# Two attention layers, two batch-normalised sign-weight convolutions and a whitening projection

A Trainium2 kernel in raw Bass, and a series of changes to it. Each change is traced through the code, then its result is given.

The kernel is written with explicit semaphores, one instruction stream per engine. Eight attention units (`ITERS`, four image pairs in each of two layers) run software-pipelined: the tensor engine projects, scores and mixes, the scalar engine evacuates PSUM and takes exponentials, the vector engine finds maxima, cuts operands into bf16 parts and adds the shortcut, and GpSimd computes remainders. Afterwards come two batch-normalised 3x3 convolutions with sign weights, then a Gram matrix, a small elimination on the vector engine and a final matmul per quarter. The eight PSUM banks are reused by hand under several names, and counted semaphores such as `qk_mm`, `x_out` and `lo_out` order every hand-over.

## The kernel

This version passes the check below.

~~~python
from contextlib import ExitStack
import concourse.bass as bass
import numpy as np
from concourse import mybir
F32 = mybir.dt.float32
F16 = mybir.dt.float16
BF16 = mybir.dt.bfloat16
U32 = mybir.dt.uint32
ALU = mybir.AluOpType
ACT = mybir.ActivationFunctionType
AX = mybir.AxisListType
P = 128
B, C, H, W = 8, 64, 16, 16
G = 2
PAIRS = B // G
N = H * W
CH = N // P
FREE = PAIRS * N
LAYERS = 2
ITERS = LAYERS * PAIRS
CQ = C // 8
CV = C // 2
PARTS = ((0, 0), (0, 1), (1, 0), (1, 1), (0, 2), (2, 0), (1, 2), (2, 1))
SPLIT = 3
DEPTH = 4
TAPS = 9
WP = W + 2
IMG = (H + 2) * WP
HALF = 512
Q = 4
CJ = C // Q
NTOT = B * N
BN_EPS = 1e-5
WARM = (4, 15, 2, 14, 3, 15)
WARM_START = (8, 4, 4, 4)
WARM_ATTENTION = 4
FP16_ROOM = 128.0
(P_BQ0, P_BK0, P_BQ1, P_BK1, P_GAMMA, P_BO, P_BV0, P_BV1, P_BNG0, P_BNB0, P_BNG1, P_BNB1,
 P_BIAS3, P_MQ1, P_MQ2, P_MK1, P_MK2) = range(17)
P_W3 = 17
P_COLS = P_W3 + Q * Q
K_ID = 0
K_MH = K_ID + P
K_FIRST = K_MH + 1
K_AVG = K_FIRST
K_DIF = K_AVG + P
K_REP = K_DIF + P
K_ONES = K_REP + Q * P
K_MASKJ = K_ONES + P
K_MASKF = K_MASKJ + C
K_HOT = K_MASKF + P
K_EPSN = K_HOT + Q
K_COLS = K_EPSN + C + 1
SHIFTS = SPLIT * G * CH
A_Q0, A_K0, A_V0, A_O0, A_Q1, A_K1, A_V1 = (P * n for n in range(7))
A_COLS = 7 * P
def constants():
    part = np.arange(P)
    same_c = part[:, None] % C == part[None, :] % C
    same_g = part[:, None] // C == part[None, :] // C
    k = np.zeros((P, K_COLS), np.float32)
    k[:, K_ID:K_ID + P] = np.eye(P)
    k[:, K_AVG:K_AVG + P] = 0.5 * same_c
    k[:, K_DIF:K_DIF + P] = np.where(same_c, np.where(same_g, 0.5, -0.5), 0)
    for q in range(Q):
        k[:C, K_REP + q * P:K_REP + (q + 1) * P] = (
            (part[:C, None] // CJ == q) & (part[:C, None] % CJ == part[None, :] % CJ))
    k[:, K_ONES:K_ONES + P] = 1.0 / (P * C * TAPS)
    k[:, K_MASKJ:K_MASKJ + C] = part[:, None] % CJ == part[None, :C] % CJ
    k[:, K_MASKF:K_MASKF + P] = same_g & (part[:, None] % CJ == part[None, :] % CJ)
    k[:, K_HOT:K_HOT + Q] = (part[:, None] % C) // CJ == np.arange(Q)
    k[:C, K_EPSN:K_EPSN + C] = BN_EPS * NTOT * np.eye(C)
    k[:, K_MH] = -0.5
    return k
def selectors():
    rows = np.arange(SHIFTS)[:, None, None] % (G * CH)
    return np.broadcast_to(rows == np.arange(G * CH)[None, :, None], (SHIFTS, G * CH, P)).astype(np.float32)
def build(nc, x, attn_w, params, consts, select, conv_w, out):
    with ExitStack() as ctx:
        def sb(name, shape, dt=F32):
            return ctx.enter_context(nc.sbuf_tensor(name, shape, dt))
        def sem(name):
            return ctx.enter_context(nc.semaphore(name))
        xs = [sb(f"x{n}", [P, FREE]) for n in range(LAYERS + 1)]
        aw = sb("aw", [P, A_COLS])
        prm = sb("prm", [P, P_COLS])
        kst = sb("kst", [P, K_COLS])
        sel = sb("sel", [SHIFTS, G * CH, P])
        cw = [sb(f"cw{n}", [P, TAPS, C]) for n in range(2)]
        wv0 = sb("wv0", [P, P])
        const0 = sb("const0", [P, 1])
        proj = sb("proj", [P, 2, 2, N])
        cut1 = sb("cut1", [P, 2, N], BF16)
        rest = sb("rest", [P, 2, N])
        cut2 = sb("cut2", [P, 2, N], BF16)
        qk = sb("qk", [P, DEPTH, 2, N], BF16)
        vt = sb("vt", [P, 2, CH, P])
        negmax = sb("negmax", [P, 2, G * CH])
        junk = sb("junk", [P, G * CH, N], BF16)
        total = sb("total", [P, 2, G * CH])
        lntot = sb("lntot", [P, 2, G * CH])
        shift = sb("shift", [P, G * CH])
        shift_r = sb("shift_r", [P, G * CH])
        shift_p = sb("shift_p", [P, 2, SPLIT, G * CH], BF16)
        shift_t = sb("shift_t", [SHIFTS, 2, P], BF16)
        sel16 = sb("sel16", [SHIFTS, G * CH, P], BF16)
        probs = sb("probs", [P, 2, G, CH, N])
        ident16 = sb("ident16", [P, P], BF16)
        stats = [sb(f"stats{n}", [P, 6 * k]) for n, k in ((0, PAIRS), (1, PAIRS), (2, 1))]
        mv = [sb(f"mv{n}", [P, 2]) for n in range(3)]
        comb = [sb(f"comb{n}", [P, 3]) for n in range(2)]
        pre = sb("pre", [P, 1])
        var = [sb(f"var{n}", [P, 1]) for n in range(2)]
        rstd = [sb(f"rstd{n}", [P, 1]) for n in range(2)]
        bn_s = [sb(f"bn_s{n}", [P, 1]) for n in range(2)]
        bn_b = [sb(f"bn_b{n}", [P, 1]) for n in range(2)]
        bn_t = [sb(f"bn_t{n}", [P, 8]) for n in range(2)]
        sign = [sb(f"sign{n}", [P, TAPS, C]) for n in range(2)]
        taps = [sb(f"taps{n}", [P, TAPS, C], BF16) for n in range(2)]
        wabs = [sb(f"wabs{n}", [P, 1]) for n in range(2)]
        emean = sb("emean", [P, 2])
        act32 = sb("act32", [P, FREE])
        conv_in = [[sb(f"conv_in{n}{g}", [P, PAIRS, H + 2, WP], F16) for g in range(G)] for n in range(2)]
        xc = sb("xc", [P, FREE])
        yc = sb("yc", [P, FREE])
        warm = sb("warm", [P, HALF], BF16)
        yt = sb("yt", [P, FREE // P, G, C + 1])
        gmask = sb("gmask", [C, Q, CJ])
        cov = sb("cov", [C, Q + 1])
        dmean = sb("dmean", [P, 1])
        means = sb("means", [P, Q])
        dd = sb("dd", [P, Q, Q])
        own = sb("own", [P, Q])
        bias3 = sb("bias3", [P, 1])
        tt = sb("tt", [P, Q, 2 * Q])
        upd = sb("upd", [P, Q, 2 * Q])
        inv = sb("inv", [P, Q - 1])
        dpiv = sb("dpiv", [P, 1])
        piv = sb("piv", [P, 1])
        prod = sb("prod", [P, Q, Q])
        coef = sb("coef", [P, Q])
        placed = sb("placed", [P, G, Q, CJ])
        final_w = sb("final_w", [P, G, Q, CJ])
        res = sb("res", [P, FREE])
        banks = [ctx.enter_context(nc.psum_tensor(f"bank{n}", [P, HALF], F32)) for n in range(8)]
        pb_qk, pb_v, pb_pv = banks[0], banks[1], banks[3]
        pb_shift = pb_v[:].bitcast(BF16)[:, 4 * P:5 * P]
        pb_s, pb_t = [banks[n] for n in (2, 4, 5)], banks[6:8]
        pb_conv = [[banks[n] for n in ns] for ns in ((0, 1, 4, 5), (6, 7, 2, 0))]
        pb_small = banks[3]
        pb_e = banks[2]
        pb_yt = banks[4:6]
        pb_gram = banks[1]
        pb_out = pb_conv[1]
        pb_warm = banks[6]
        pb_mean = banks[7]
        R_COL = 8
        D_COL = R_COL + Q * (Q + 1)
        x_in = [sem(f"x_in{n}") for n in range(PAIRS)]
        qk0_in, vo0_in, aw1_in = sem("qk0_in"), sem("vo0_in"), sem("aw1_in")
        prm_in, id_in, sel_in, kst_in = sem("prm_in"), sem("id_in"), sem("sel_in"), sem("kst_in")
        cw_in = [sem(f"cw_in{n}") for n in range(2)]
        pads_set = sem("pads_set")
        wv0_mm, wv0_set, const0_set = sem("wv0_mm"), sem("wv0_set"), sem("const0_set")
        qk_mm, qk_out = sem("qk_mm"), sem("qk_out")
        v_mm, v_out = sem("v_mm"), sem("v_out")
        s_mm, max_out = sem("s_mm"), sem("max_out")
        parts_out = sem("parts_out")
        total_out, ln_out, shift_out = sem("total_out"), sem("ln_out"), sem("shift_out")
        rows_mm, rows_out = sem("rows_mm"), sem("rows_out")
        id16_set, sel_set = sem("id16_set"), sem("sel_set")
        pow2_out = sem("pow2_out")
        cut_out, rest_out = sem("cut_out"), sem("rest_out")
        t_mm, exp_out = sem("t_mm"), sem("exp_out")
        pv_mm, x_out = sem("pv_mm"), sem("x_out")
        dve_step, w3_set = sem("dve_step"), sem("w3_set")
        sign_out, taps_out = sem("sign_out"), sem("taps_out")
        wabs_out, e_mm = sem("wabs_out"), sem("e_mm")
        bn_v = sem("bn_v")
        comb_mm = sem("comb_mm")
        var_out, rstd_out, bn_out = sem("var_out"), sem("rstd_out"), sem("bn_out")
        act_out, hi0_out, hi1_out, lo_out = sem("act_out"), sem("hi0_out"), sem("hi1_out"), sem("lo_out")
        conv_mm = sem("conv_mm")
        yc_out = sem("yc_out")
        yt_mm, yt_out = sem("yt_mm"), sem("yt_out")
        gram_mm, cov_out, rep_mm = sem("gram_mm"), sem("cov_out"), sem("rep_mm")
        piv_in, piv_out = sem("piv_in"), sem("piv_out")
        fw_out, fin_mm, stored = sem("fw_out"), sem("fin_mm"), sem("stored")
        bias_mm, bias_out = sem("bias_mm"), sem("bias_out")
        res_act, res_dve = sem("res_act"), sem("res_dve")
        ones_set, dmean_out, warm_set = sem("ones_set"), sem("dmean_out"), sem("warm_set")
        block = ctx.enter_context(nc.Block())
        def x_of(i):
            lay, b = divmod(i, PAIRS)
            return xs[lay][:, b * N:(b + 1) * N]
        def wait_x(eng, i):
            if i < PAIRS:
                eng.wait_ge(x_in[i], 16)
            else:
                eng.wait_ge(x_out, i - PAIRS + 1)
        def lanes(g):
            return slice(g * C, (g + 1) * C)
        def quarter(q):
            return slice(q * N, (q + 1) * N)
        def padded(t, rows, q):
            return t[rows, q, 1:H + 1, 1:W + 1]
        def img(ap):
            return ap.rearrange("p (r w) -> p r w", r=H)
        @block.sync
        def _(sp):
            sp.dma_start(xs[0][:, quarter(0)], x[:, quarter(0)]).then_inc(x_in[0], 16)
            sp.dma_start(prm[:], params).then_inc(prm_in, 16)
            sp.dma_start(aw[:, A_V0:A_Q1], attn_w[:, A_V0:A_Q1]).then_inc(vo0_in, 16)
            sp.dma_start(xs[0][:, quarter(1)], x[:, quarter(1)]).then_inc(x_in[1], 16)
            sp.dma_start(kst[:, 0:K_FIRST], consts[:, 0:K_FIRST]).then_inc(id_in, 16)
            sp.dma_start(sel[:], select).then_inc(sel_in, 16)
            for b in range(2, PAIRS):
                sp.dma_start(xs[0][:, quarter(b)], x[:, quarter(b)]).then_inc(x_in[b], 16)
            sp.dma_start(aw[:, A_Q1:], attn_w[:, A_Q1:]).then_inc(aw1_in, 16)
            for n in range(2):
                sp.dma_start(cw[n][:], conv_w[n].rearrange("p (t c) -> p t c", t=TAPS)).then_inc(cw_in[n], 16)
            sp.dma_start(kst[:, K_FIRST:], consts[:, K_FIRST:]).then_inc(kst_in, 16)
            for k in range(PAIRS):
                sp.wait_ge((res_act, res_dve)[k % 2], k // 2 + 1)
                sp.dma_start(out[:, quarter(k)], res[:, quarter(k)]).then_inc(stored, 16)
            sp.wait_ge(stored, 16 * PAIRS)
        @block.gpsimd
        def _(pool):
            zeroed = [t[:].rearrange("p b r w -> p (b r w)").bitcast(U32) for t in conv_in[0] + conv_in[1]]
            nc.gpsimd.memset(yt[:, :, :, C:C + 1], 1.0).then_inc(ones_set, 1)
            for i in range(ITERS):
                pool.wait_ge(cut_out, 2 * i + 2)
                if i >= 1:
                    pool.wait_ge(parts_out, i)
                nc.gpsimd.tensor_tensor(rest[:], proj[:, i % 2], cut1[:], ALU.subtract).then_inc(rest_out, 1)
                if i < len(zeroed):
                    nc.gpsimd.memset(zeroed[i], 0).then_inc(pads_set, 1)
            for n in range(2):
                pool.wait_ge(sign_out, n + 1)
                pool.wait_ge(pow2_out, n + 1)
                nc.gpsimd.tensor_scalar(taps[n][:], sign[n][:], bn_t[n][:, 2:3], 1.0,
                                        ALU.mult, ALU.mult).then_inc(taps_out, 1)
            pool.wait_ge(id_in, 16)
            mh = kst[:, K_MH:K_MH + 1]
            for n in range(2):
                pool.wait_ge(var_out, n + 1)
                nc.gpsimd.tensor_tensor(rstd[n][:], var[n][:], mh, ALU.pow).then_inc(rstd_out, 1)
            pool.wait_ge(piv_in, 1)
            nc.gpsimd.tensor_tensor(piv[:], dpiv[:], mh, ALU.pow).then_inc(piv_out, 1)
        @block.scalar
        def _(act):
            act.dma_start(aw[:, A_Q0:A_V0], attn_w[:, A_Q0:A_V0]).then_inc(qk0_in, 16)
            nc.scalar.preload_act_table_set("natural_log_exp_and_others")
            act.wait_ge(prm_in, 16)
            def value_weights():
                act.wait_ge(wv0_mm, 1)
                nc.scalar.activation(wv0[:], pb_e[:, 0:P], ACT.Identity,
                                     scale=prm[:, P_GAMMA:P_GAMMA + 1]).then_inc(wv0_set, 1)
            def project_out(i):
                act.wait_ge(qk_mm, i + 1)
                if i >= 2:
                    act.wait_ge(parts_out, i - 1)
                bq, bk = (P_BQ0, P_BK0) if i < PAIRS else (P_BQ1, P_BK1)
                for o, bias in enumerate((bq, bk)):
                    nc.scalar.activation(proj[:, i % 2, o, :], pb_qk[:, o * N:(o + 1) * N], ACT.Identity,
                                         bias=prm[:, bias:bias + 1]).then_inc(qk_out, 1)
            def totals(i, g):
                if i >= 2:
                    act.wait_ge(shift_out, i - 1)
                act.wait_ge(max_out, 2 * i + g + 1)
                for t in range(CH):
                    n = g * CH + t
                    nc.scalar.activation(junk[:, n, :], pb_s[(2 * i + g) % 3][:, t * N:(t + 1) * N], ACT.Exp,
                                         bias=negmax[:, i % 2, n:n + 1],
                                         accum_out=total[:, i % 2, n:n + 1]).then_inc(total_out, 1)
                if g == 1:
                    act.wait_ge(total_out, 4 * i + 4)
                    nc.scalar.activation(lntot[:, i % 2, :], total[:, i % 2, :], ACT.Ln).then_inc(ln_out, 1)
            def exps(i):
                if i >= 2:
                    act.wait_ge(pv_mm, i - 1)
                for g in range(G):
                    act.wait_ge(t_mm, 2 * i + g + 1)
                    nc.scalar.activation(probs[:, i % 2, g], pb_t[g][:].rearrange("p (t n) -> p t n", t=CH),
                                         ACT.Exp).then_inc(exp_out, 1)
            def values_out(i):
                act.wait_ge(v_mm, i + 1)
                if i >= 2:
                    act.wait_ge(pv_mm, i - 1)
                nc.scalar.activation(vt[:, i % 2], pb_v[:, 0:CH * P].rearrange("p (t c) -> p t c", t=CH),
                                     ACT.Identity).then_inc(v_out, 1)
            def shift_rows(i):
                act.wait_ge(rows_mm, i + 1)
                if i >= 2:
                    act.wait_ge(t_mm, 2 * (i - 1))
                nc.scalar.activation(shift_t[:, i % 2, :], pb_shift[0:SHIFTS],
                                     ACT.Identity).then_inc(rows_out, 1)
            for i in range(-3, ITERS):
                if 0 <= i + 1 < ITERS:
                    totals(i + 1, 0)
                if i >= 0:
                    shift_rows(i)
                if 0 <= i + 1 < ITERS:
                    values_out(i + 1)
                if i + 3 < ITERS:
                    project_out(i + 3)
                if i >= 0:
                    exps(i)
                if 0 <= i + 1 < ITERS:
                    totals(i + 1, 1)
                if i == -3:
                    value_weights()
                if i in (ITERS - 3, ITERS - 2):
                    n = i - (ITERS - 3)
                    act.wait_ge(cw_in[n], 16)
                    nc.scalar.activation(sign[n][:], cw[n][:], ACT.Sign).then_inc(sign_out, 1)
            for n in range(2):
                act.wait_ge(bn_out, n + 1)
                for q in range(PAIRS):
                    src = xs[LAYERS][:, quarter(q)] if n == 0 else pb_conv[0][q][:, 0:N]
                    if n == 1:
                        act.wait_ge(lo_out, 2 * q + 2)
                    nc.scalar.activation(act32[:, quarter(q)], src, ACT.Relu, scale=bn_s[n][:],
                                         bias=bn_b[n][:]).then_inc(act_out, 1)
                    if n == 0 and q == 0:
                        act.wait_ge(pads_set, 4)
                    rows = lanes(1)
                    nc.scalar.activation(padded(conv_in[n][1], rows, q), img(src[rows]), ACT.Relu,
                                         scale=bn_s[n][rows], bias=bn_b[n][rows]).then_inc(hi1_out, 1)
            act.wait_ge(ones_set, 1)
            for q in range(PAIRS):
                act.wait_ge(yt_mm, q + 1)
                nc.scalar.activation(yt[:, 2 * q:2 * q + 2, :, 0:C],
                                     pb_yt[q % 2][:, 0:2 * P].rearrange("p (k g c) -> p k g c", k=2, g=G),
                                     ACT.Identity).then_inc(yt_out, 1)
            act.wait_ge(bias_out, 1)
            for q in range(0, PAIRS, 2):
                act.wait_ge(fin_mm, q + 1)
                nc.scalar.activation(res[:, quarter(q)], pb_out[q][:, 0:N], ACT.Identity,
                                     bias=bias3[:]).then_inc(res_act, 1)
        @block.tensor
        def _(pe):
            mm = nc.tensor.matmul
            ident = kst[:, K_ID:K_ID + P]
            def value_weights():
                pe.wait_ge(vo0_in, 16)
                pe.wait_ge(prm_in, 16)
                mm(pb_e[:, 0:P], aw[0:C, A_V0:A_V0 + P], aw[0:C, A_O0:A_O0 + P], start=True, stop=True)
                mm(pb_e[:, P:P + 1], aw[0:C, A_O0:A_O0 + P], prm[0:C, P_BV0:P_BV0 + 1],
                   start=True, stop=True).then_inc(wv0_mm, 1)
            def keep_warm(count, bank=pb_warm):
                for _ in range(count):
                    mm(bank[:], warm[:, 0:P], warm[:], start=True, stop=True)
            def project(i):
                wait_x(pe, i)
                if i >= 1:
                    pe.wait_ge(qk_out, 2 * i)
                if i in (0, PAIRS):
                    pe.wait_ge(qk0_in if i == 0 else aw1_in, 16)
                q0, k0 = (A_Q0, A_K0) if i < PAIRS else (A_Q1, A_K1)
                mm(pb_qk[:, 0:N], aw[:, q0:q0 + P], x_of(i), start=True, stop=True)
                mm(pb_qk[:, N:2 * N], aw[:, k0:k0 + P], x_of(i), start=True, stop=True).then_inc(qk_mm, 1)
            def values(i):
                if i >= PAIRS:
                    wait_x(pe, i)
                if i >= 1:
                    pe.wait_ge(v_out, i)
                if i >= 2:
                    pe.wait_ge(rows_out, i - 1)
                if i == 0:
                    pe.wait_ge(wv0_set, 1)
                wv = wv0[:] if i < PAIRS else aw[:, A_V1:A_V1 + P]
                for t in range(CH):
                    last = mm(pb_v[:, t * P:(t + 1) * P], x_of(i)[:, t * P:(t + 1) * P], wv,
                              start=True, stop=True)
                last.then_inc(v_mm, 1)
            def scores(i):
                pe.wait_ge(parts_out, i + 1)
                for g in range(G):
                    unit = 2 * i + g
                    if unit >= 3:
                        pe.wait_ge(total_out, CH * (unit - 2))
                    if i == 0 and g == 0:
                        pe.wait_ge(const0_set, 1)
                    rows = slice(C * g, C * (g + 1))
                    for t in range(CH):
                        last = mm(pb_s[unit % 3][:, t * N:(t + 1) * N], qk[rows, i % DEPTH, 0, t * P:(t + 1) * P],
                                  qk[rows, i % DEPTH, 1, :], start=True, stop=True)
                    last.then_inc(s_mm, 1)
            def scores_t(i):
                pe.wait_ge(rows_out, i + 1)
                if i == 0:
                    pe.wait_ge(sel_set, 1)
                for g in range(G):
                    if i >= 1:
                        pe.wait_ge(exp_out, 2 * i - 1 + g)
                    rows = slice(C * g, C * (g + 1))
                    for t in range(CH):
                        mm(pb_t[g][:, t * N:(t + 1) * N], qk[rows, i % DEPTH, 1, t * P:(t + 1) * P],
                           qk[rows, i % DEPTH, 0, :], start=True, stop=True, skip_group_check=True)
                        for u in range(CH):
                            col = t * N + u * P
                            last = mm(pb_t[g][:, col:col + P], sel16[:, g * CH + u, :], shift_t[:, i % 2, :],
                                      start=False, stop=True, skip_group_check=True)
                    last.then_inc(t_mm, 1)
            def shifts_to_rows(i):
                pe.wait_ge(shift_out, i + 1)
                if i == 0:
                    pe.wait_ge(id16_set, 1)
                nc.tensor.transpose(pb_shift[0:SHIFTS],
                                    shift_p[:, i % 2].rearrange("p s n -> p (s n)"),
                                    ident16[:]).then_inc(rows_mm, 1)
            def mix(i):
                pe.wait_ge(v_out, i + 1)
                if i >= 1:
                    pe.wait_ge(x_out, i)
                for g in range(G):
                    pe.wait_ge(exp_out, 2 * i + g + 1)
                    for t in range(CH):
                        last = mm(pb_pv[g * C:(g + 1) * C, 0:N], vt[:, i % 2, t, g * C:(g + 1) * C],
                                  probs[:, i % 2, g, t, :], start=(t == 0), stop=(t == CH - 1))
                last.then_inc(pv_mm, 1)
            pe.wait_ge(warm_set, 1)
            keep_warm(WARM_START[0], pb_pv)
            for i in range(-3, ITERS):
                if i + 3 < ITERS:
                    project(i + 3)
                if i == -3:
                    value_weights()
                if i < 0:
                    keep_warm(WARM_START[i + 4], pb_pv)
                if i + 3 >= ITERS:
                    pe.wait_ge(qk_out, 2 * ITERS)
                    keep_warm(WARM_ATTENTION, pb_qk)
                if i >= 0:
                    shifts_to_rows(i)
                    scores_t(i)
                if 0 <= i + 2 < ITERS:
                    scores(i + 2)
                if i >= 0:
                    mix(i)
                if 0 <= i + 2 < ITERS:
                    values(i + 2)
            def combine(n):
                mm(pb_small[:, 0:2], kst[:, K_AVG:K_AVG + P], mv[n][:], start=True, stop=True)
                mm(pb_small[:, 2:3], kst[:, K_DIF:K_DIF + P], mv[n][:, 0:1], start=True,
                   stop=True).then_inc(comb_mm, 1)
            def conv_taps(n, q, some):
                for k in some:
                    dy, dx = divmod(k, 3)
                    for g in range(G):
                        last = mm(img(pb_conv[n][q][lanes(g), 0:N]), taps[n][:, k, :],
                                  conv_in[n][g][:, q, dy:dy + H, dx:dx + W],
                                  start=(k == 0), stop=(k == TAPS - 1))
                if k == TAPS - 1:
                    last.then_inc(conv_mm, 1)
            def conv(n, q):
                pe.wait_ge(lo_out, 2 * (n * PAIRS + q + 1))
                conv_taps(n, q, range(TAPS))
            def transposed(q):
                pe.wait_ge(yc_out, q + 1)
                if q >= 2:
                    pe.wait_ge(yt_out, q - 1)
                for k in range(2):
                    col = (2 * q + k) * P
                    last = nc.tensor.transpose(pb_yt[q % 2][:, k * P:(k + 1) * P], yc[:, col:col + P], ident)
                last.then_inc(yt_mm, 1)
            def gram(q):
                pe.wait_ge(yt_out, q + 1)
                for k in range(2 * q, 2 * q + 2):
                    for g in range(G):
                        last = mm(pb_gram[0:C, 0:C + 1], yt[:, k, g, 0:C], yt[:, k, g, :], start=False,
                                  stop=(q == PAIRS - 1 and k == 2 * q + 1 and g == G - 1))
                if q == PAIRS - 1:
                    last.then_inc(gram_mm, 1)
            keep_warm(WARM[0], pb_qk)
            pe.wait_ge(bn_v, 1)
            pe.wait_ge(x_out, ITERS)
            combine(0)
            pe.wait_ge(wabs_out, 2)
            for n in range(2):
                last = mm(pb_mean[:, n:n + 1], kst[:, K_ONES:K_ONES + P], wabs[n][:],
                          start=True, stop=True)
            last.then_inc(e_mm, 1)
            keep_warm(WARM[1], pb_qk)
            pe.wait_ge(taps_out, 2)
            for q in range(PAIRS):
                conv(0, q)
            keep_warm(WARM[2])
            pe.wait_ge(bn_v, 2)
            combine(1)
            keep_warm(WARM[3])
            conv(1, 0)
            conv(1, 1)
            pe.wait_ge(bn_v, 3)
            mm(pb_small[:, 0:1], kst[:, K_AVG:K_AVG + P], mv[2][:, 0:1], start=True, stop=True).then_inc(comb_mm, 1)
            conv(1, 2)
            mm(pb_gram[0:C, 0:C + 1], kst[0:C, K_ID:K_ID + C], kst[0:C, K_EPSN:K_EPSN + C + 1],
               start=True, stop=False)
            transposed(0)
            pe.wait_ge(lo_out, 4 * PAIRS)
            conv_taps(1, PAIRS - 1, range(0, 4))
            gram(0)
            transposed(1)
            conv_taps(1, PAIRS - 1, range(4, TAPS))
            transposed(2)
            gram(1)
            transposed(3)
            gram(2)
            gram(3)
            keep_warm(WARM[4])
            pe.wait_ge(cov_out, 2)
            for q in range(Q):
                mm(pb_small[:, R_COL + q * (Q + 1):R_COL + (q + 1) * (Q + 1)],
                   kst[0:C, K_REP + q * P:K_REP + (q + 1) * P], cov[:], start=True, stop=True)
            mm(pb_small[:, D_COL:D_COL + 1], kst[0:C, K_AVG:K_AVG + P], cov[:, Q:Q + 1],
               start=True, stop=True).then_inc(rep_mm, 1)
            keep_warm(WARM[5])
            pe.wait_ge(fw_out, 1)
            pe.wait_ge(dmean_out, 1)
            mix_w = final_w[:].rearrange("p g q j -> p (g q j)")
            mm(pb_small[:, D_COL + 1:D_COL + 2], mix_w, dmean[:], start=True, stop=True).then_inc(bias_mm, 1)
            for q in range(PAIRS):
                mm(pb_out[q][:, 0:N], mix_w, yc[:, quarter(q)], start=True, stop=True).then_inc(fin_mm, 1)
        @block.vector
        def _(dve):
            ve = nc.vector
            steps = [0]
            def step(ins):
                ins.then_inc(dve_step, 1)
                steps[0] += 1
                dve.wait_ge(dve_step, steps[0])
            ve.memset(warm[:].bitcast(U32), 0).then_inc(warm_set, 1)
            dve.wait_ge(prm_in, 16)
            def power_of_two(n):
                t, col = bn_t[n], (P_BNG0, P_BNG1)[n]
                step(ve.tensor_reduce(t[:, 0:1], prm[:, col:col + 2], AX.X, ALU.max, apply_absolute_value=True))
                step(ve.tensor_scalar(t[:, 1:2], t[:, 0:1], 1e-30, 1.0 / FP16_ROOM, ALU.max, ALU.mult))
                step(ve.tensor_scalar(t[:, 2:3].bitcast(U32), t[:, 1:2].bitcast(U32), 0x7F800000, None,
                                      ALU.bitwise_and))
                ve.reciprocal(t[:, 3:4], t[:, 2:3]).then_inc(pow2_out, 1)
                dve.wait_ge(pow2_out, n + 1)
                step(ve.tensor_scalar(t[:, 4:6], prm[:, col:col + 2], t[:, 3:4], None, ALU.mult))
            def layer_constants():
                dve.wait_ge(wv0_set, 1)
                ve.tensor_scalar(const0[:], pb_e[:, P:P + 1], prm[:, P_BO:P_BO + 1],
                                 prm[:, P_GAMMA:P_GAMMA + 1], ALU.add, ALU.mult).then_inc(const0_set, 1)
                dve.wait_ge(id_in, 16)
                ve.tensor_copy(ident16[:], kst[:, K_ID:K_ID + P]).then_inc(id16_set, 1)
                dve.wait_ge(sel_in, 16)
                ve.tensor_copy(sel16[:], sel[:]).then_inc(sel_set, 1)
            def weight_sum(n):
                dve.wait_ge(cw_in[n], 16)
                ve.tensor_reduce(wabs[n][:], cw[n][:], AX.XY, ALU.add,
                                 apply_absolute_value=True).then_inc(wabs_out, 1)
            def maxima(i, g):
                if i >= 2:
                    dve.wait_ge(shift_out, i - 1)
                dve.wait_ge(s_mm, 2 * i + g + 1)
                ve.tensor_reduce(negmax[:, i % 2, g * CH:(g + 1) * CH],
                                 pb_s[(2 * i + g) % 3][:].rearrange("p (t n) -> p t n", t=CH),
                                 AX.X, ALU.max, negate=True).then_inc(max_out, 1)
            def cut_first(i):
                dve.wait_ge(qk_out, 2 * i + 2)
                if i >= 1:
                    dve.wait_ge(rest_out, i)
                for o, m in enumerate((P_MQ1, P_MK1)):
                    ve.tensor_scalar(cut1[:, o], proj[:, i % 2, o], prm[:, m:m + 1], None,
                                     ALU.mult).then_inc(cut_out, 1)
            def cut_second(i):
                dve.wait_ge(rest_out, i + 1)
                for o, m in enumerate((P_MQ2, P_MK2)):
                    last = ve.tensor_scalar(cut2[:, o], rest[:, o], prm[:, m:m + 1], None, ALU.mult)
                step(last)
                if i >= DEPTH:
                    dve.wait_ge(t_mm, 2 * (i - DEPTH + 1))
                ve.tensor_tensor(qk[:, i % DEPTH], rest[:], cut2[:], ALU.subtract).then_inc(parts_out, 1)
            def shifts(i):
                dve.wait_ge(ln_out, i + 1)
                if i >= 2:
                    dve.wait_ge(rows_mm, i - 1)
                p = shift_p[:, i % 2]
                ve.tensor_tensor(shift[:], negmax[:, i % 2, :], lntot[:, i % 2, :], ALU.subtract)
                step(ve.tensor_tensor(p[:, 0, :], negmax[:, i % 2, :], lntot[:, i % 2, :], ALU.subtract))
                ve.tensor_tensor(shift_r[:], shift[:], p[:, 0, :], ALU.subtract)
                step(ve.tensor_tensor(p[:, 1, :], shift[:], p[:, 0, :], ALU.subtract))
                ve.tensor_tensor(p[:, 2, :], shift_r[:], p[:, 1, :], ALU.subtract).then_inc(shift_out, 1)
            def add_shortcut(i):
                lay, b = divmod(i, PAIRS)
                dve.wait_ge(pv_mm, i + 1)
                const = const0[:] if lay == 0 else prm[:, P_BV1:P_BV1 + 1]
                cols = slice(b * N, (b + 1) * N)
                ve.scalar_tensor_tensor(xs[lay + 1][:, cols], pb_pv[:, 0:N], const, xs[lay][:, cols],
                                        ALU.add, ALU.add).then_inc(x_out, 1)
            def statistics(i):
                b = i - PAIRS
                dve.wait_ge(x_out, i + 1)
                step(ve.bn_stats(stats[0][:, 6 * b:6 * b + 6], xs[LAYERS][:, b * N:(b + 1) * N]))
            for i in range(-3, ITERS + 1):
                if i >= 1:
                    add_shortcut(i - 1)
                if 0 <= i < ITERS:
                    shifts(i)
                if 0 <= i + 2 < ITERS:
                    cut_second(i + 2)
                if 0 <= i + 1 < ITERS:
                    maxima(i + 1, 1)
                if i + 3 < ITERS:
                    cut_first(i + 3)
                if 0 <= i + 2 < ITERS:
                    maxima(i + 2, 0)
                if i > PAIRS:
                    statistics(i - 1)
                if i == -3:
                    layer_constants()
                if i in (ITERS - 3, ITERS - 2):
                    weight_sum(i - (ITERS - 3))
                    power_of_two(i - (ITERS - 3))
            ve.tensor_copy(tt[:, :, Q:2 * Q],
                           prm[:, P_W3:P_W3 + Q * Q].rearrange("p (i r) -> p i r", i=Q)).then_inc(w3_set, 1)
            dve.wait_ge(kst_in, 16)
            for n in range(2):
                if n == 1:
                    dve.wait_ge(e_mm, 1)
                    step(ve.tensor_copy(emean[:], pb_mean[:, 0:2]))
                    step(ve.tensor_scalar(bn_t[1][:, 4:5], bn_t[1][:, 4:5], emean[:, 0:1], None, ALU.mult))
                    step(ve.tensor_tensor(bn_t[1][:, 6:7], emean[:, 0:1], emean[:, 0:1], ALU.mult))
                    for q in range(PAIRS):
                        dve.wait_ge(conv_mm, q + 1)
                        step(ve.bn_stats(stats[1][:, 6 * q:6 * q + 6], pb_conv[0][q][:, 0:N]))
                ve.bn_aggr(mv[n][:], stats[n][:]).then_inc(bn_v, 1)
                dve.wait_ge(comb_mm, n + 1)
                t = bn_t[n]
                step(ve.tensor_copy(comb[n][:], pb_small[:, 0:3]))
                c = comb[n]
                step(ve.scalar_tensor_tensor(var[n][:], c[:, 2:3], c[:, 2:3], c[:, 1:2], ALU.mult, ALU.add))
                factor = 1.0 if n == 0 else t[:, 6:7]
                ve.tensor_scalar(var[n][:], var[n][:], factor, BN_EPS, ALU.mult, ALU.add).then_inc(var_out, 1)
                dve.wait_ge(rstd_out, n + 1)
                step(ve.tensor_tensor(bn_s[n][:], t[:, 4:5], rstd[n][:], ALU.mult))
                ve.scalar_tensor_tensor(bn_b[n][:], c[:, 0:1], bn_s[n][:], t[:, 5:6], ALU.mult, ALU.subtract,
                                        reverse1=True).then_inc(bn_out, 1)
                dve.wait_ge(pads_set, 4)
                for q in range(PAIRS):
                    at = n * PAIRS + q
                    dve.wait_ge(act_out, at + 1)
                    ve.tensor_copy(padded(conv_in[n][0], lanes(0), q),
                                   img(act32[lanes(0), quarter(q)])).then_inc(hi0_out, 1)
                    for g, hi_out in enumerate((hi0_out, hi1_out)):
                        dve.wait_ge(hi_out, at + 1)
                        ve.tensor_tensor(padded(conv_in[n][g], lanes(1 - g), q),
                                         img(act32[lanes(g), quarter(q)]), padded(conv_in[n][g], lanes(g), q),
                                         ALU.subtract).then_inc(lo_out, 1)
            first = quarter(0)
            dve.wait_ge(conv_mm, PAIRS + 1)
            step(ve.scalar_tensor_tensor(yc[:, first], pb_conv[1][0][:, 0:N], emean[:, 1:2],
                                         xs[LAYERS][:, first], ALU.mult, ALU.add))
            step(ve.bn_stats(stats[2][:], yc[:, first]))
            ve.bn_aggr(mv[2][:], stats[2][:]).then_inc(bn_v, 1)
            dve.wait_ge(comb_mm, 3)
            step(ve.tensor_copy(pre[:], pb_small[:, 0:1]))
            ve.tensor_scalar(yc[:, first], yc[:, first], pre[:], None, ALU.subtract).then_inc(yc_out, 1)
            step(ve.tensor_scalar(xc[:, N:], xs[LAYERS][:, N:], pre[:], None, ALU.subtract))
            for q in range(1, PAIRS):
                dve.wait_ge(conv_mm, PAIRS + q + 1)
                ve.scalar_tensor_tensor(yc[:, quarter(q)], pb_conv[1][q][:, 0:N], emean[:, 1:2],
                                        xc[:, quarter(q)], ALU.mult, ALU.add).then_inc(yc_out, 1)
            dve.wait_ge(gram_mm, 1)
            ve.tensor_copy(cov[:, Q:Q + 1], pb_gram[0:C, C:C + 1]).then_inc(cov_out, 1)
            step(ve.tensor_tensor(gmask[:].rearrange("p q j -> p (q j)"), pb_gram[0:C, 0:C],
                                  kst[0:C, K_MASKJ:K_MASKJ + C], ALU.mult))
            ve.tensor_reduce(cov[:, 0:Q], gmask[:], AX.X, ALU.add).then_inc(cov_out, 1)
            dve.wait_ge(rep_mm, 1)
            dve.wait_ge(w3_set, 1)
            rep = pb_small[:, R_COL:R_COL + Q * (Q + 1)].rearrange("p (i r) -> p i r", i=Q)
            step(ve.tensor_scalar(means[:], rep[:, :, Q], 1.0 / NTOT, None, ALU.mult))
            step(ve.tensor_tensor(dd[:], means[:].unsqueeze(2).to_broadcast([P, Q, Q]),
                                  means[:].unsqueeze(1).to_broadcast([P, Q, Q]), ALU.mult))
            step(ve.scalar_tensor_tensor(tt[:, :, 0:Q], rep[:, :, 0:Q], 1.0 / NTOT, dd[:], ALU.mult,
                                         ALU.subtract))
            for j in range(Q - 1):
                left, rows = Q - 1 - j, 2 * Q - 1 - j
                step(ve.reciprocal(inv[:, j:j + 1], tt[:, j, j:j + 1]))
                col = tt[:, j:j + 1, j + 1:].to_broadcast([P, left, rows])
                lij = tt[:, j, j + 1:Q].unsqueeze(2).to_broadcast([P, left, rows])
                step(ve.scalar_tensor_tensor(upd[:, j + 1:, j + 1:], col, inv[:, j:j + 1], lij,
                                             ALU.mult, ALU.mult))
                step(ve.tensor_tensor(tt[:, j + 1:, j + 1:], tt[:, j + 1:, j + 1:], upd[:, j + 1:, j + 1:],
                                      ALU.subtract))
            hot = kst[:, K_HOT:K_HOT + Q]
            diag = tt[:].rearrange("p i r -> p (i r)")[:, 0:(Q - 1) * (2 * Q + 1) + 1:2 * Q + 1]
            step(ve.tensor_tensor(own[:], diag, hot, ALU.mult))
            ve.tensor_reduce(dpiv[:], own[:], AX.X, ALU.add).then_inc(piv_in, 1)
            step(ve.tensor_tensor(prod[:], tt[:, :, Q:2 * Q].rearrange("p i r -> p r i"),
                                  hot.unsqueeze(1).to_broadcast([P, Q, Q]), ALU.mult))
            step(ve.tensor_reduce(coef[:], prod[:], AX.X, ALU.add))
            ve.tensor_scalar(dmean[:], pb_small[:, D_COL:D_COL + 1], -2.0 / NTOT, None,
                             ALU.mult).then_inc(dmean_out, 1)
            spread = coef[:].unsqueeze(1).unsqueeze(3).to_broadcast([P, G, Q, CJ])
            step(ve.tensor_tensor(placed[:], kst[:, K_MASKF:K_MASKF + P]
                                  .rearrange("p (g q j) -> p g q j", g=G, q=Q), spread, ALU.mult))
            dve.wait_ge(piv_out, 1)
            ve.tensor_scalar(final_w[:], placed[:], piv[:], None, ALU.mult).then_inc(fw_out, 1)
            dve.wait_ge(bias_mm, 1)
            ve.tensor_scalar(bias3[:], pb_small[:, D_COL + 1:D_COL + 2], prm[:, P_BIAS3:P_BIAS3 + 1], None,
                             ALU.add).then_inc(bias_out, 1)
            dve.wait_ge(bias_out, 1)
            for q in range(1, PAIRS, 2):
                dve.wait_ge(fin_mm, q + 1)
                ve.tensor_scalar(res[:, quarter(q)], pb_out[q][:, 0:N], bias3[:], None,
                                 ALU.add).then_inc(res_dve, 1)
def kernel(**inputs):
    import concourse.bacc as bacc
    from concourse.bass_utils import run_bass_kernel_spmd
    a = {name: np.asarray(v) for name, v in inputs.items()}
    def halves(m):
        return np.concatenate([m, m], axis=0)
    def diagonal(m, rows=C):
        out = np.zeros((P, P), m.dtype)
        out[0:m.shape[0], 0:m.shape[1]] = m
        out[rows:rows + m.shape[0], C:C + m.shape[1]] = m
        return out
    x = a["x"].reshape(G, PAIRS, C, N).transpose(0, 2, 1, 3).reshape(P, FREE)
    def groups(m):
        out = np.zeros(m.shape[:-1] + (C,), m.dtype)
        for n in range(len(PARTS)):
            out[..., n * CQ:(n + 1) * CQ] = m
        return out
    attn_w = np.concatenate([
        diagonal(groups(a["L0_conv_Wq"].T)), diagonal(groups(a["L0_conv_Wk"].T)),
        diagonal(a["L0_conv_Wv"], CV), diagonal(a["L0_conv_Wo"].T, CV),
        diagonal(groups(a["L1_conv_Wq"].T)), diagonal(groups(a["L1_conv_Wk"].T)),
        diagonal(a["L1_conv_Wv"].T)], axis=1)
    params = np.zeros((P, P_COLS), np.float32)
    for g in range(G):
        row = g * C
        for lay, (pq, pk) in enumerate(((P_BQ0, P_BK0), (P_BQ1, P_BK1))):
            params[row:row + C, pq] = groups(a[f"L{lay}_conv_bq"])
            params[row:row + C, pk] = groups(a[f"L{lay}_conv_bk"])
        for n, (part_q, part_k) in enumerate(PARTS):
            at = slice(row + n * CQ, row + (n + 1) * CQ)
            params[at, P_MQ1], params[at, P_MQ2] = part_q >= 1, part_q == 2
            params[at, P_MK1], params[at, P_MK2] = part_k >= 1, part_k == 2
        params[g * CV:(g + 1) * CV, P_BV0] = a["L0_conv_bv"]
    params[:, P_GAMMA] = a["L0_conv_gamma"][0]
    for col, name in ((P_BO, "L0_conv_bo"), (P_BV1, "L1_conv_bv"), (P_BNG0, "L2_conv_gamma0"),
                      (P_BNB0, "L2_conv_beta0"), (P_BNG1, "L2_conv_gamma1"), (P_BNB1, "L2_conv_beta1")):
        params[:, col] = halves(a[name])
    params[:, P_BIAS3] = halves(a["L3_conv_bias"].reshape(C))
    w3 = a["L3_conv_weight"].transpose(2, 1, 0).reshape(CJ, Q * Q)
    params[:, P_W3:P_W3 + Q * Q] = np.concatenate([w3] * (G * Q), axis=0)
    conv_w = [halves(a[f"L2_conv_w{n}"].reshape(C, C, TAPS).transpose(1, 2, 0).reshape(C, TAPS * C))
              for n in range(2)]
    nc = bacc.Bacc("TRN2", target_bir_lowering=False, num_devices=1)
    arrays = {"x_in": x, "attn_w": attn_w, "params": params, "consts": constants(),
              "select": selectors().reshape(SHIFTS, G * CH * P),
              "conv_w0": conv_w[0], "conv_w1": conv_w[1]}
    arrays = {name: np.ascontiguousarray(v) for name, v in arrays.items()}
    t = {name: nc.dram_tensor(name, v.shape, mybir.dt.from_np(v.dtype), kind="ExternalInput").ap()
         for name, v in arrays.items()}
    out = nc.dram_tensor("out", (P, FREE), F32, kind="ExternalOutput").ap()
    build(nc, t["x_in"], t["attn_w"], t["params"], t["consts"],
          t["select"].rearrange("p (n m) -> p n m", n=G * CH), [t["conv_w0"], t["conv_w1"]], out)
    r = run_bass_kernel_spmd(nc, [arrays], core_ids=[0])
    got = r.results[0]["out"]
    return got.reshape(G, C, PAIRS, N).transpose(0, 2, 1, 3).reshape(B, C, H, W)
~~~

## The check

Each version is built for the chip and then run in the instruction-level simulator with its race detector on. The run must end, and the outputs must be finite and agree with the reference within bounds. A version can fail by a data race (a PSUM bank conflict among them), a semaphore race, a deadlock, NaN or inf, wrong values, a read of memory that it has not written, or a refusal by the build. The simulator fills memory that was never written with NaN and refuses most reads of bytes that still belong to an earlier tile.

## Change 1, to the kernel above

~~~diff
--- before.py
+++ after.py
@@ -33,7 +33,7 @@
 BN_EPS = 1e-5
 WARM = (4, 15, 2, 14, 3, 15)
 WARM_START = (8, 4, 4, 4)
-WARM_ATTENTION = 4
+WARM_ATTENTION = (3, 2, 1)
 FP16_ROOM = 128.0
 (P_BQ0, P_BK0, P_BQ1, P_BK1, P_GAMMA, P_BO, P_BV0, P_BV1, P_BNG0, P_BNB0, P_BNG1, P_BNB1,
  P_BIAS3, P_MQ1, P_MQ2, P_MK1, P_MK2) = range(17)
@@ -351,7 +351,7 @@
             def keep_warm(count, bank=pb_warm):
                 for _ in range(count):
                     mm(bank[:], warm[:, 0:P], warm[:], start=True, stop=True)
-            def project(i):
+            def project(i, parts):
                 wait_x(pe, i)
                 if i >= 1:
                     pe.wait_ge(qk_out, 2 * i)
@@ -424,20 +424,26 @@
             keep_warm(WARM_START[0], pb_pv)
             for i in range(-3, ITERS):
                 if i + 3 < ITERS:
-                    project(i + 3)
+                    project(i + 3, (0, 1) if i < 0 else (0,))
                 if i == -3:
                     value_weights()
                 if i < 0:
                     keep_warm(WARM_START[i + 4], pb_pv)
                 if i + 3 >= ITERS:
                     pe.wait_ge(qk_out, 2 * ITERS)
-                    keep_warm(WARM_ATTENTION, pb_qk)
+                    keep_warm(WARM_ATTENTION[0], pb_qk)
                 if i >= 0:
                     shifts_to_rows(i)
+                    if i + 3 < ITERS:
+                        project(i + 3, (1,))
+                    else:
+                        keep_warm(WARM_ATTENTION[1], pb_qk)
                     scores_t(i)
                 if 0 <= i + 2 < ITERS:
                     scores(i + 2)
                 if i >= 0:
+                    if i + 3 >= ITERS:
+                        keep_warm(WARM_ATTENTION[2], pb_qk)
                     mix(i)
                 if 0 <= i + 2 < ITERS:
                     values(i + 2)
@@ -613,9 +619,9 @@
                     statistics(i - 1)
                 if i == -3:
                     layer_constants()
-                if i in (ITERS - 3, ITERS - 2):
-                    weight_sum(i - (ITERS - 3))
-                    power_of_two(i - (ITERS - 3))
+                if i in (ITERS - 2, ITERS - 1):
+                    weight_sum(i - (ITERS - 2))
+                    power_of_two(i - (ITERS - 2))
             ve.tensor_copy(tt[:, :, Q:2 * Q],
                            prm[:, P_W3:P_W3 + Q * Q].rearrange("p (i r) -> p i r", i=Q)).then_inc(w3_set, 1)
             dve.wait_ge(kst_in, 16)
~~~

The change gives `project` a `parts` argument and calls it twice per iteration from `i = 0`, spreads the late `keep_warm` matmuls over three points, and runs `weight_sum` and `power_of_two` one iteration later. Two things are to be checked: whether `qk_mm` rises once per projection and `pb_qk` stays unwritten while `project_out` reads it, and whether `wabs_out` and `pow2_out` still arrive without a wait cycle.

The diff changes the signature to `def project(i, parts):` but leaves the body as it was, so `parts` is never read. Each call issues both matmuls, into `pb_qk[:, 0:N]` and `pb_qk[:, N:2 * N]`, and ends in `.then_inc(qk_mm, 1)`. Three prologue calls bring `qk_mm` to 3. At `i = 0`, `project(3, (0,))` brings it to 4, `shifts_to_rows(0)` follows, and `project(3, (1,))` writes both halves again and brings it to 5.

`project_out(3)` waits for `qk_mm` at 4, so the first call releases it. The second call's `pe.wait_ge(qk_out, 2 * i)` asks for 6, a count the first call already met. Nothing holds the second pair of matmuls back while the scalar engine reads bank 0 on the same partitions.

`wabs_out` and `pow2_out` still reach 2, in vector iterations 6 and 7. The tensor and GpSimd waits on them stand after those streams' attention loops, so no cycle forms there. The second projection and the read of `pb_qk` remain unordered, which is a data race.

Verdict: it fails with a data race.

Result: the version failed with a data race.

~~~text
PsumBankConflict: PSUM bank conflict (core 0): Activation READ(bank0) and the earlier PE WRITE(bank0) both use PSUM bank 0, partitions 0-31, and nothing orders them: the earlier instruction is PE instruction #45 and engine Activation is only synchronized with PE instructions through #43. Two engines may not access one 2048-byte PSUM bank within the same 32-partition quadrant at the same time, reads included and whether or not their bytes overlap (here partitions 0-127 on PE and 0-127 on Activation): the bank is one single-ported RAM per partition and the hardware does not arbitrate. On trn2 the NEFF runs to completion and NRT reports TRAINIUM_NC_ERROR_TYPE_PSUM_COLLISION (NRT_EXEC_COMPLETED_WITH_ERR, code 1004), a colliding read can return corrupted data and a colliding Activation or DVE write is mostly dropped; measured for every pairing of a PE write, an Activation read or write and a DVE read or write in one block, clean across quadrants and across banks. Order the two with a semaphore wait, or put them on different banks. (neuron-cc's scheduler fences such pairs, in a pass concourse does not run; Tile serializes the accesses to each PSUM bank.)
[cut]
~~~

## Change 2, to the kernel above

~~~diff
--- before.py
+++ after.py
@@ -153,7 +153,7 @@
         pb_gram = banks[1]
         pb_out = pb_conv[1]
         pb_warm = banks[6]
-        pb_mean = banks[7]
+        E_COL = 4
         R_COL = 8
         D_COL = R_COL + Q * (Q + 1)
         x_in = [sem(f"x_in{n}") for n in range(PAIRS)]
@@ -479,7 +479,7 @@
             combine(0)
             pe.wait_ge(wabs_out, 2)
             for n in range(2):
-                last = mm(pb_mean[:, n:n + 1], kst[:, K_ONES:K_ONES + P], wabs[n][:],
+                last = mm(pb_small[:, E_COL + n:E_COL + n + 1], kst[:, K_ONES:K_ONES + P], wabs[n][:],
                           start=True, stop=True)
             last.then_inc(e_mm, 1)
             keep_warm(WARM[1], pb_qk)
@@ -622,7 +622,7 @@
             for n in range(2):
                 if n == 1:
                     dve.wait_ge(e_mm, 1)
-                    step(ve.tensor_copy(emean[:], pb_mean[:, 0:2]))
+                    step(ve.tensor_copy(emean[:], pb_small[:, E_COL:E_COL + 2]))
                     step(ve.tensor_scalar(bn_t[1][:, 4:5], bn_t[1][:, 4:5], emean[:, 0:1], None, ALU.mult))
                     step(ve.tensor_tensor(bn_t[1][:, 6:7], emean[:, 0:1], emean[:, 0:1], ALU.mult))
                     for q in range(PAIRS):
~~~

The change moves the two weight-mean matmul results from `pb_mean` in bank 7 to columns `E_COL` and `E_COL + 1` of `pb_small` in bank 3. Two things are to be checked: whether the matmuls into `pb_small` at `E_COL` are ordered against the vector engine's copy of `pb_small[:, 0:3]` into `comb[0]`, and whether the `E_COL` columns keep their values until the copy into `emean`.

`combine(0)` writes columns 0 to 2 of `pb_small`, which is bank 3, and raises `comb_mm` to 1. Next the tensor stream waits for `wabs_out` at 2, already raised in vector iterations 5 and 6, and issues the mean matmuls into columns 4 and 5. On the vector engine `dve.wait_ge(comb_mm, n + 1)` passes at 1, and `step(ve.tensor_copy(comb[n][:], pb_small[:, 0:3]))` reads bank 3. That engine waits for `e_mm` only under `if n == 1:`, later in its stream.

So the copy and the mean matmuls run unordered. Their columns are disjoint, but the Trainium skill's page "PSUM — Partial Sum Buffer" forbids two engines in one bank and 32-partition quadrant at once, whatever the columns. Both accesses span 128 partitions.

The second place holds. No line writes columns 4 and 5 between the matmuls and the copy into `emean`. `combine(1)` waits for `bn_v` at 2, raised after that copy, and writes only columns 0 to 2. The collision in bank 3 is a data race.

Verdict: it fails with a data race.

Result: the version failed with a data race.

~~~text
PsumBankConflict: PSUM bank conflict (core 0): DVE READ(bank3) and the earlier PE WRITE(bank3) both use PSUM bank 3, partitions 0-31, and nothing orders them: the earlier instruction is PE instruction #242 and engine DVE is only synchronized with PE instructions through #240. Two engines may not access one 2048-byte PSUM bank within the same 32-partition quadrant at the same time, reads included and whether or not their bytes overlap (here partitions 0-127 on PE and 0-127 on DVE): the bank is one single-ported RAM per partition and the hardware does not arbitrate. On trn2 the NEFF runs to completion and NRT reports TRAINIUM_NC_ERROR_TYPE_PSUM_COLLISION (NRT_EXEC_COMPLETED_WITH_ERR, code 1004), a colliding read can return corrupted data and a colliding Activation or DVE write is mostly dropped; measured for every pairing of a PE write, an Activation read or write and a DVE read or write in one block, clean across quadrants and across banks. Order the two with a semaphore wait, or put them on different banks. (neuron-cc's scheduler fences such pairs, in a pass concourse does not run; Tile serializes the accesses to each PSUM bank.)
[cut]
~~~

## Change 3, to the kernel above

~~~diff
--- before.py
+++ after.py
@@ -613,9 +613,9 @@
                     statistics(i - 1)
                 if i == -3:
                     layer_constants()
-                if i in (ITERS - 3, ITERS - 2):
-                    weight_sum(i - (ITERS - 3))
-                    power_of_two(i - (ITERS - 3))
+                if i in (ITERS - 2, ITERS - 1):
+                    weight_sum(i - (ITERS - 2))
+                    power_of_two(i - (ITERS - 2))
             ve.tensor_copy(tt[:, :, Q:2 * Q],
                            prm[:, P_W3:P_W3 + Q * Q].rearrange("p (i r) -> p i r", i=Q)).then_inc(w3_set, 1)
             dve.wait_ge(kst_in, 16)
~~~

The change runs `weight_sum` and `power_of_two` one iteration later in the vector engine's attention loop, at `ITERS - 2` and `ITERS - 1`. Two things are to be checked: whether every reader of `wabs` and `bn_t` still waits for the later writes through `wabs_out`, `pow2_out` or `dve_step`, and whether no engine waiting on `wabs_out` or `pow2_out` withholds something the vector engine needs first.

`wabs` has one reader, the tensor stream's mean matmuls, behind `pe.wait_ge(wabs_out, 2)`; the two `weight_sum` calls still raise it twice. GpSimd reads `bn_t[n][:, 2:3]` behind `pool.wait_ge(pow2_out, n + 1)`. That column is written under `step`, so it is finished before the `reciprocal` that raises `pow2_out` starts. Columns 4 and 5 are also written under `step`, and their readers follow on the vector engine itself, after the loop. Every reader stays behind its writer.

`weight_sum` needs only `cw_in[n]`, from loads that SP issues without a wait. The tensor engine reaches its `wabs_out` wait after `bn_v` at 1, which the vector engine raises after iteration 7, so the count already stands at 2. GpSimd waits for `pow2_out` after its own loop of 8, and the last `rest_out` it gives is consumed by `cut_second(7)` in vector iteration 5. From iteration 6 the vector loop needs `ln_out`, `rows_mm`, `s_mm` and `pv_mm` from the other engines, none of which passes through `taps_out`. Its later `rstd_out` wait comes after both `pow2_out` increments, so no circle closes.

Verdict: it passes the check.

Result: the version passed the check.

## Change 4, on top of change 3

~~~diff
--- before.py
+++ after.py
@@ -597,10 +597,12 @@
                 dve.wait_ge(x_out, i + 1)
                 step(ve.bn_stats(stats[0][:, 6 * b:6 * b + 6], xs[LAYERS][:, b * N:(b + 1) * N]))
             for i in range(-3, ITERS + 1):
-                if i >= 1:
+                if 1 <= i <= PAIRS:
                     add_shortcut(i - 1)
                 if 0 <= i < ITERS:
                     shifts(i)
+                if i > PAIRS:
+                    add_shortcut(i - 1)
                 if 0 <= i + 2 < ITERS:
                     cut_second(i + 2)
                 if 0 <= i + 1 < ITERS:
@@ -613,12 +615,27 @@
                     statistics(i - 1)
                 if i == -3:
                     layer_constants()
+                if i == ITERS - 1:
+                    ve.tensor_copy(tt[:, :, Q:2 * Q],
+                                   prm[:, P_W3:P_W3 + Q * Q].rearrange("p (i r) -> p i r", i=Q)).then_inc(w3_set, 1)
                 if i in (ITERS - 2, ITERS - 1):
                     weight_sum(i - (ITERS - 2))
                     power_of_two(i - (ITERS - 2))
-            ve.tensor_copy(tt[:, :, Q:2 * Q],
-                           prm[:, P_W3:P_W3 + Q * Q].rearrange("p (i r) -> p i r", i=Q)).then_inc(w3_set, 1)
             dve.wait_ge(kst_in, 16)
+            def parts(n, q):
+                if q == 0:
+                    src = xs[LAYERS][:, quarter(0)] if n == 0 else pb_conv[0][0][:, 0:N]
+                    step(ve.tensor_scalar(act32[:, quarter(0)], src, bn_s[n][:], bn_b[n][:], ALU.mult, ALU.add))
+                    step(ve.tensor_scalar(act32[:, quarter(0)], act32[:, quarter(0)], 0.0, None, ALU.max))
+                else:
+                    dve.wait_ge(act_out, n * (PAIRS - 1) + q)
+                    ve.tensor_copy(padded(conv_in[n][0], lanes(0), q),
+                                   img(act32[lanes(0), quarter(q)])).then_inc(hi0_out, 1)
+                for g, hi_out in enumerate((hi0_out, hi1_out)):
+                    dve.wait_ge(hi_out, n * PAIRS + q + 1)
+                    ve.tensor_tensor(padded(conv_in[n][g], lanes(1 - g), q),
+                                     img(act32[lanes(g), quarter(q)]), padded(conv_in[n][g], lanes(g), q),
+                                     ALU.subtract).then_inc(lo_out, 1)
             for n in range(2):
                 if n == 1:
                     dve.wait_ge(e_mm, 1)
~~~

The change places second-layer `add_shortcut` calls after `shifts`, moves the `tt` weight copy into the loop's iteration `ITERS - 1`, and defines a function `parts` for the convolution inputs. Two things are to be checked: whether `ln_out` for `shifts(i)` can be reached before `add_shortcut(i - 1)` raises `x_out`, and whether the `act_out`, `hi0_out` and `lo_out` counts awaited match those the executed code produces.

For `i` from 5 to 7, `shifts(i)` waits for `ln_out` at `i + 1`, raised by `totals(i, 1)` in scalar iteration `i - 1`. That follows `exps(i - 1)`, which needs `scores_t(i - 1)` in tensor iteration `i - 1`. Up to there the tensor stream has waited for `x_out` at `i - 2` in `mix(i - 2)`, and, for `i = 5`, at 4 in `project(7)`. Both counts come from vector iterations before `i`. The count that `add_shortcut(i - 1)` raises, `i`, is first awaited on another engine by `mix(i)`, which comes later. So `shifts(i)` can go first, and `statistics(i - 1)` still follows the shortcut.

The new `parts` is never called; the printed loop over `n` and `q` still runs. The scalar engine raises `act_out` and `hi1_out` once per quarter, 8 each. The vector engine raises `hi0_out` 8 times and `lo_out` 16 times. Waits of `at + 1`, and on the tensor engine up to `4 * PAIRS`, which is 16, match those counts.

The moved `tt` copy reads `prm` after `prm_in`, and `dve.wait_ge(w3_set, 1)` still guards its use.

Verdict: it passes the check.

Result: the version passed the check.

## Change 5, on top of change 3

~~~diff
--- before.py
+++ after.py
@@ -153,7 +153,7 @@
         pb_gram = banks[1]
         pb_out = pb_conv[1]
         pb_warm = banks[6]
-        pb_mean = banks[7]
+        E_COL = HALF // 2
         R_COL = 8
         D_COL = R_COL + Q * (Q + 1)
         x_in = [sem(f"x_in{n}") for n in range(PAIRS)]
@@ -175,7 +175,7 @@
         pv_mm, x_out = sem("pv_mm"), sem("x_out")
         dve_step, w3_set = sem("dve_step"), sem("w3_set")
         sign_out, taps_out = sem("sign_out"), sem("taps_out")
-        wabs_out, e_mm = sem("wabs_out"), sem("e_mm")
+        wabs_out, e_out = sem("wabs_out"), sem("e_out")
         bn_v = sem("bn_v")
         comb_mm = sem("comb_mm")
         var_out, rstd_out, bn_out = sem("var_out"), sem("rstd_out"), sem("bn_out")
@@ -250,6 +250,11 @@
         @block.scalar
         def _(act):
             act.dma_start(aw[:, A_Q0:A_V0], attn_w[:, A_Q0:A_V0]).then_inc(qk0_in, 16)
+            act.dma_start(aw[:, A_V0:A_Q1], attn_w[:, A_V0:A_Q1]).then_inc(vo0_in, 16)
+            act.dma_start(kst[:, 0:K_FIRST], consts[:, 0:K_FIRST]).then_inc(id_in, 16)
+            act.dma_start(sel[:], select).then_inc(sel_in, 16)
+            act.dma_start(aw[:, A_Q1:], attn_w[:, A_Q1:]).then_inc(aw1_in, 16)
+            act.dma_start(kst[:, K_FIRST:], consts[:, K_FIRST:]).then_inc(kst_in, 16)
             nc.scalar.preload_act_table_set("natural_log_exp_and_others")
             act.wait_ge(prm_in, 16)
             def value_weights():
@@ -310,10 +315,10 @@
                     totals(i + 1, 1)
                 if i == -3:
                     value_weights()
-                if i in (ITERS - 3, ITERS - 2):
-                    n = i - (ITERS - 3)
-                    act.wait_ge(cw_in[n], 16)
-                    nc.scalar.activation(sign[n][:], cw[n][:], ACT.Sign).then_inc(sign_out, 1)
+                if i == -1:
+                    for n in range(2):
+                        act.wait_ge(cw_in[n], 16)
+                        nc.scalar.activation(sign[n][:], cw[n][:], ACT.Sign).then_inc(sign_out, 1)
             for n in range(2):
                 act.wait_ge(bn_out, n + 1)
                 for q in range(PAIRS):
@@ -414,6 +419,12 @@
                 pe.wait_ge(v_out, i + 1)
                 if i >= 1:
                     pe.wait_ge(x_out, i)
+                if i == PAIRS:
+                    pe.wait_ge(kst_in, 16)
+                    pe.wait_ge(wabs_out, 2)
+                    for n in range(2):
+                        mm(pb_pv[:, E_COL + n:E_COL + n + 1], kst[:, K_ONES:K_ONES + P], wabs[n][:],
+                           start=True, stop=True)
                 for g in range(G):
                     pe.wait_ge(exp_out, 2 * i + g + 1)
                     for t in range(CH):
@@ -477,11 +488,6 @@
             pe.wait_ge(bn_v, 1)
             pe.wait_ge(x_out, ITERS)
             combine(0)
-            pe.wait_ge(wabs_out, 2)
-            for n in range(2):
-                last = mm(pb_mean[:, n:n + 1], kst[:, K_ONES:K_ONES + P], wabs[n][:],
-                          start=True, stop=True)
-            last.then_inc(e_mm, 1)
             keep_warm(WARM[1], pb_qk)
             pe.wait_ge(taps_out, 2)
             for q in range(PAIRS):
@@ -549,10 +555,13 @@
                 ve.tensor_copy(ident16[:], kst[:, K_ID:K_ID + P]).then_inc(id16_set, 1)
                 dve.wait_ge(sel_in, 16)
                 ve.tensor_copy(sel16[:], sel[:]).then_inc(sel_set, 1)
-            def weight_sum(n):
-                dve.wait_ge(cw_in[n], 16)
-                ve.tensor_reduce(wabs[n][:], cw[n][:], AX.XY, ALU.add,
-                                 apply_absolute_value=True).then_inc(wabs_out, 1)
+            def weight_sums():
+                for n in range(2):
+                    dve.wait_ge(cw_in[n], 16)
+                    ve.tensor_reduce(wabs[n][:], cw[n][:], AX.XY, ALU.add,
+                                     apply_absolute_value=True).then_inc(wabs_out, 1)
+                ve.tensor_copy(tt[:, :, Q:2 * Q],
+                               prm[:, P_W3:P_W3 + Q * Q].rearrange("p (i r) -> p i r", i=Q)).then_inc(w3_set, 1)
             def maxima(i, g):
                 if i >= 2:
                     dve.wait_ge(shift_out, i - 1)
@@ -589,6 +598,8 @@
                 lay, b = divmod(i, PAIRS)
                 dve.wait_ge(pv_mm, i + 1)
                 const = const0[:] if lay == 0 else prm[:, P_BV1:P_BV1 + 1]
+                if i == PAIRS:
+                    ve.tensor_copy(emean[:], pb_pv[:, E_COL:E_COL + 2]).then_inc(e_out, 1)
                 cols = slice(b * N, (b + 1) * N)
                 ve.scalar_tensor_tensor(xs[lay + 1][:, cols], pb_pv[:, 0:N], const, xs[lay][:, cols],
                                         ALU.add, ALU.add).then_inc(x_out, 1)
@@ -596,6 +607,10 @@
                 b = i - PAIRS
                 dve.wait_ge(x_out, i + 1)
                 step(ve.bn_stats(stats[0][:, 6 * b:6 * b + 6], xs[LAYERS][:, b * N:(b + 1) * N]))
+                if i == PAIRS:
+                    dve.wait_ge(e_out, 1)
+                    step(ve.tensor_scalar(bn_t[1][:, 4:5], bn_t[1][:, 4:5], emean[:, 0:1], None, ALU.mult))
+                    step(ve.tensor_tensor(bn_t[1][:, 6:7], emean[:, 0:1], emean[:, 0:1], ALU.mult))
             for i in range(-3, ITERS + 1):
                 if i >= 1:
                     add_shortcut(i - 1)
@@ -613,18 +628,14 @@
                     statistics(i - 1)
                 if i == -3:
                     layer_constants()
-                if i in (ITERS - 2, ITERS - 1):
-                    weight_sum(i - (ITERS - 2))
-                    power_of_two(i - (ITERS - 2))
-            ve.tensor_copy(tt[:, :, Q:2 * Q],
-                           prm[:, P_W3:P_W3 + Q * Q].rearrange("p (i r) -> p i r", i=Q)).then_inc(w3_set, 1)
+                if i == -2:
+                    power_of_two(0)
+                if i == -1:
+                    weight_sums()
+                    power_of_two(1)
             dve.wait_ge(kst_in, 16)
             for n in range(2):
                 if n == 1:
-                    dve.wait_ge(e_mm, 1)
-                    step(ve.tensor_copy(emean[:], pb_mean[:, 0:2]))
-                    step(ve.tensor_scalar(bn_t[1][:, 4:5], bn_t[1][:, 4:5], emean[:, 0:1], None, ALU.mult))
-                    step(ve.tensor_tensor(bn_t[1][:, 6:7], emean[:, 0:1], emean[:, 0:1], ALU.mult))
                     for q in range(PAIRS):
                         dve.wait_ge(conv_mm, q + 1)
                         step(ve.bn_stats(stats[1][:, 6 * q:6 * q + 6], pb_conv[0][q][:, 0:N]))
~~~

The change adds five input loads to the scalar queue, computes the weight means inside `mix(PAIRS)` in spare `pb_pv` columns, and moves the sign, weight-sum and power-of-two work earlier. Two things are to be checked: whether 16 on `vo0_in`, `id_in`, `sel_in`, `aw1_in` and `kst_in` means the destination is complete and no longer being written, and whether `add_shortcut(PAIRS)` reads finished means at `E_COL`.

The scalar queue now loads `aw[:, A_V0:A_Q1]`, `kst[:, 0:K_FIRST]`, `sel`, `aw[:, A_Q1:]` and `kst[:, K_FIRST:]`, while the same five `dma_start` lines still stand in the `sp` block. Each of the five semaphores climbs to 32 from two transfers into one destination, and every wait asks for 16.

Neither queue waits for `vo0_in` before its load, so the two writes of `aw[:, A_V0:A_Q1]` are unordered. The Trainium skill's page "DMA: Bandwidth & Descriptors" says that two DMAs in flight on one semaphore can fill a count with each other's engine completions. `pe.wait_ge(vo0_in, 16)` can therefore pass with weights still missing. The other four pairs share the fault; the `vo0_in` pair is issued first of the five on both queues.

The `E_COL` place holds. The means go to columns 256 and 257 of `pb_pv`, outside `0:N`, after `x_out` at 4 and before the mixing matmuls that raise `pv_mm` to 5. `add_shortcut(PAIRS)` waits for that 5. The doubled loads remain a data race.

Verdict: it fails with a data race.

Result: the version failed with a data race.

~~~text
RaceCondition: Single-core race (core 0)
WRITE(aw) without proper synchronization with prior op WRITE(aw) that updates vo0_in to 16, but this WRITE only waited on vo0_in >= 0. Both are SDMA packets (numbered per (queue, engine) ring, over the whole run, in the order their producers registered them): prior is packets on HWDGE queue of Activation (qActDynamicHW) engines 0,1,2,3,4,5,6,7,8,9,10,11,12,13,14,15 (#1 on engine 0); current is packets on HWDGE queue of SP (qSPDynamicHW) engines 0,1,2,3,4,5,6,7,8,9,10,11,12,13,14,15 (#2 on engine 0): different DMA queues, and nothing but a waited semaphore orders packets across queues. Remedy:  [cut]
[cut]
~~~

## Change 6, on top of change 3

~~~diff
--- before.py
+++ after.py
@@ -33,7 +33,7 @@
 BN_EPS = 1e-5
 WARM = (4, 15, 2, 14, 3, 15)
 WARM_START = (8, 4, 4, 4)
-WARM_ATTENTION = 4
+WARM_ATTENTION = (3, 2, 1)
 FP16_ROOM = 128.0
 (P_BQ0, P_BK0, P_BQ1, P_BK1, P_GAMMA, P_BO, P_BV0, P_BV1, P_BNG0, P_BNB0, P_BNG1, P_BNB1,
  P_BIAS3, P_MQ1, P_MQ2, P_MK1, P_MK2) = range(17)
@@ -351,15 +351,17 @@
             def keep_warm(count, bank=pb_warm):
                 for _ in range(count):
                     mm(bank[:], warm[:, 0:P], warm[:], start=True, stop=True)
-            def project(i):
+            def project(i, parts):
                 wait_x(pe, i)
                 if i >= 1:
                     pe.wait_ge(qk_out, 2 * i)
                 if i in (0, PAIRS):
                     pe.wait_ge(qk0_in if i == 0 else aw1_in, 16)
-                q0, k0 = (A_Q0, A_K0) if i < PAIRS else (A_Q1, A_K1)
-                mm(pb_qk[:, 0:N], aw[:, q0:q0 + P], x_of(i), start=True, stop=True)
-                mm(pb_qk[:, N:2 * N], aw[:, k0:k0 + P], x_of(i), start=True, stop=True).then_inc(qk_mm, 1)
+                for o in parts:
+                    w = ((A_Q0, A_K0) if i < PAIRS else (A_Q1, A_K1))[o]
+                    last = mm(pb_qk[:, o * N:(o + 1) * N], aw[:, w:w + P], x_of(i), start=True, stop=True)
+                if 1 in parts:
+                    last.then_inc(qk_mm, 1)
             def values(i):
                 if i >= PAIRS:
                     wait_x(pe, i)
@@ -424,20 +426,26 @@
             keep_warm(WARM_START[0], pb_pv)
             for i in range(-3, ITERS):
                 if i + 3 < ITERS:
-                    project(i + 3)
+                    project(i + 3, (0, 1) if i < 0 else (0,))
                 if i == -3:
                     value_weights()
                 if i < 0:
                     keep_warm(WARM_START[i + 4], pb_pv)
                 if i + 3 >= ITERS:
                     pe.wait_ge(qk_out, 2 * ITERS)
-                    keep_warm(WARM_ATTENTION, pb_qk)
+                    keep_warm(WARM_ATTENTION[0], pb_qk)
                 if i >= 0:
                     shifts_to_rows(i)
+                    if i + 3 < ITERS:
+                        project(i + 3, (1,))
+                    else:
+                        keep_warm(WARM_ATTENTION[1], pb_qk)
                     scores_t(i)
                 if 0 <= i + 2 < ITERS:
                     scores(i + 2)
                 if i >= 0:
+                    if i + 3 >= ITERS:
+                        keep_warm(WARM_ATTENTION[2], pb_qk)
                     mix(i)
                 if 0 <= i + 2 < ITERS:
                     values(i + 2)
~~~

The change splits `project` by a `parts` argument so that, from `i = 0`, the second half is issued after `shifts_to_rows`, and it spreads the late `keep_warm` matmuls over three points. Two things are to be checked: whether each `qk_mm` increment means both halves of `pb_qk` hold one projection that `project_out` can read undisturbed, and whether the new order leaves no wait cycle through `qk_out` and `rows_out`.

Here the body obeys the argument: `for o in parts:` writes only half `o`, and `if 1 in parts:` guards the increment. Projections 0 to 2 pass `(0, 1)` and raise `qk_mm` once. Projections 3 to 7 raise it only in the `(1,)` call, so 8 increments meet the waits of `project_out(i)` at `i + 1`. The Trainium skill's page "TensorE: Matmul & The Clock Gate" states that matmuls complete in program order, so the increment also covers half 0. Both calls wait for `qk_out` at `2 * i`, which means the previous two reads are done. The `keep_warm` matmuls on `pb_qk` run from iteration 5, after `qk_out` at 16, the last read.

In tensor iteration `i`, the second half repeats waits that the first half already passed, so it cannot block. `shifts_to_rows(i)` needs `shifts(i)`, whose `ln_out` comes from scalar iteration `i - 1` and which precedes `cut_first(i + 3)` on the vector engine, so it needs nothing from projection `i + 3`. On the scalar engine `shift_rows(i)` precedes `project_out(i + 3)`, and `exps(i)` follows. `scores_t(i)` gets `rows_out` at `i + 1` from that earlier call, so no circle closes.

Verdict: it passes the check.

Result: the version passed the check.
